# A change to a kernel

A Trainium2 kernel in Tile for eight cores. Each change is traced through the code before it is run; then its result is given, and at the end why.

## The inputs

From the reference program:

~~~python
kernel_name = 'mk_adj_preln_d1_adj_r2_330335'
_drawn_inputs = setup_float32
def setup_float32(seed: int=0):
    np.random.seed(seed)
    _w = jnp.asarray
    def _rec_inputs():
        import jax
        import jax.numpy as jnp
        _gk = jax.random.key(0)
        x = -0.003407 + 1.001 * jax.random.normal(jax.random.fold_in(_gk, 1), (64, 128, 128), jnp.float32)
        _a = jax.random.bernoulli(jax.random.fold_in(_gk, 2), 0.015625, (64, 128, 128))
        _a = jnp.logical_or(_a, jnp.swapaxes(_a, -1, -2))
        _a = jnp.logical_or(_a, jnp.eye(128, dtype=bool))
        _af = _a.astype(jnp.float32)
        _af = _af * jax.random.uniform(jax.random.fold_in(_gk, 3), (64, 128, 128), jnp.float32, 0.05, 1)
        adj = _af
        return (x, adj)
    x, adj = _rec_inputs()
    def _L0_gnn_setup():
        import jax, jax.numpy as jnp
        import numpy as np
        B, S, H, HID = (1, 512, 128, 128)
        LN_EPS = 1e-05
        def _layernorm(y, gamma, beta):
            mu = jnp.mean(y, axis=-1, keepdims=True)
            var = jnp.mean(jnp.square(y - mu), axis=-1, keepdims=True)
            return (y - mu) * jax.lax.rsqrt(var + LN_EPS) * gamma + beta
        key = jax.random.key(0)
        ks = jax.random.split(key, 8)
        x = jax.random.normal(ks[0], (B, S, H), dtype=jnp.float32)
        adj = jax.random.uniform(ks[1], (B, S, S), dtype=jnp.float32)
        W1 = jax.random.normal(ks[2], (2 * H, HID), dtype=jnp.float32) / np.sqrt(2 * H)
        b1 = jnp.zeros((HID,), dtype=jnp.float32)
        W2 = jax.random.normal(ks[3], (HID, HID), dtype=jnp.float32) / np.sqrt(HID)
        b2 = jnp.zeros((HID,), dtype=jnp.float32)
        gamma = jnp.ones((HID,), dtype=jnp.float32)
        beta = jnp.zeros((HID,), dtype=jnp.float32)
        return {'x': x, 'adj': adj, 'W1': W1, 'b1': b1, 'W2': W2, 'b2': b2, 'gamma': gamma, 'beta': beta}
    _L0_gnn_all = _L0_gnn_setup()
    _L0_gnn_in = {k: v for k, v in _L0_gnn_all.items() if k in ('W1', 'b1', 'W2', 'b2', 'gamma', 'beta')}
    del _L0_gnn_all
    return {'x': x, 'adj': adj, 'L0_gnn_W1': _L0_gnn_in['W1'], 'L0_gnn_b1': _L0_gnn_in['b1'], 'L0_gnn_W2': _L0_gnn_in['W2'], 'L0_gnn_b2': _L0_gnn_in['b2'], 'L0_gnn_gamma': _L0_gnn_in['gamma'], 'L0_gnn_beta': _L0_gnn_in['beta']}
def setup_float32(seed=0):
    import zlib
    import numpy as np
    out = dict(_drawn_inputs(seed))
    spreads = {'L0_gnn_b1': (0.0, 0.1),
     'L0_gnn_b2': (0.0, 0.1),
     'L0_gnn_gamma': (1.0, 0.2),
     'L0_gnn_beta': (0.0, 0.1)}
    factors = {}
    for name, (base, spread) in spreads.items():
        noise = np.random.default_rng([zlib.crc32(name.encode()), seed]).standard_normal(out[name].shape)
        drawn = base * np.exp(spread * noise) if base else spread * noise
        out[name] = jnp.asarray(drawn.astype(out[name].dtype))
    for name, factor in factors.items():
        out[name] = (out[name] * factor).astype(out[name].dtype)
    return out
def setup_inputs():
    return {k: jnp.asarray(v).astype(jnp.bfloat16) for k, v in setup_float32(0).items()}
~~~

## The kernel

This version passes the check below. Parts that the changes do not touch are left out, as marked.

~~~python
from contextlib import ExitStack
from concourse import bass, mybir
from concourse.bass import MemoryType
from concourse.libnrt import PhysicalAddress
from concourse.replica_groups import get_dma_mask_from_physical, logical_to_physical_core_id
BF = mybir.dt.bfloat16
F32 = mybir.dt.float32
I32 = mybir.dt.int32
U16 = mybir.dt.uint16
ALU = mybir.AluOpType
ACT = mybir.ActivationFunctionType
AX = mybir.AxisListType
LN_EPS = 1e-5
class Plan:
    SLOTS = {"O": 2, "B": 2, "W": 1, "V": 1}
    def __init__(self):
        self.tasks, self.done = {}, {}
    def given(self, name, at):
        self.done[name] = ("-", at)
    def add(self, name, eng, dur, fn, deps=(), alloc=None, frees=None, lag=0.0, due=None,
            quiet=None, alt=None):
        assert name not in self.tasks, name
        self.tasks[name] = dict(name=name, eng=eng, dur=dur, fn=fn, deps=list(deps), alloc=alloc, frees=frees,
                                lag=lag, due=due, quiet=quiet, alt=alt)
    def order(self, start):
# ... lines 26 to 34 left out
        def latest(n):
            if n not in late:
                t = tasks[n]
                end = min([latest(m) - (0.13 if tasks[m]["eng"] == t["eng"] else 0.2) for m in succ[n]]
                          + [1e3 if t["due"] is None else t["due"]])
                late[n] = end - t["dur"] - t["lag"]
            return late[n]
# ... lines 42 to 46 left out
        while left:
# ... lines 48 to 73 left out
            self.done[n] = t["eng"], at + t["dur"] + t["lag"]
            if t["alloc"]:
                rings[t["alloc"]].pop(0)
            if t["frees"]:
                rings[t["frees"]].append(at + t["dur"] + 0.2)
            seq.append(t)
        return seq
def input_shard_spec():
    c = ("core_a", "core_b", "hbm")
    return {"x": (c, None, None), "adj": (c, None, None)}
def kernel(tc, ins, outs):
# ... lines 85 to 87 left out
    gamma, beta = ins["L0_gnn_gamma"], ins["L0_gnn_beta"]
    out = outs[0]
    NB, T = 8, 6
    V = 16 - T
    BIG = float(1 << 23)
    NORM = [(0, 2), (2, 4), (4, 8)]
    NP = NB // 2
    with ExitStack() as es:
        const = es.enter_context(tc.sbuf_pool(name="const", bufs=1))
        work = es.enter_context(tc.sbuf_pool(name="work", bufs=4))
        deep = es.enter_context(tc.sbuf_pool(name="deep", bufs=10))
        keep = es.enter_context(tc.sbuf_pool(name="keep", bufs=10))
        dram = es.enter_context(tc.tile_pool(name="dram", bufs=1, space=MemoryType.DRAM))
        psb = es.enter_context(tc.psum_pool(name="psb", bufs=2))
        pso = es.enter_context(tc.psum_pool(name="pso", bufs=2))
        ps1 = es.enter_context(tc.psum_pool(name="ps1", bufs=1))
        def ctile(name, shape, dt):
            return const.tile(shape, dt, name=name)
        xs = ctile("xs", [128, NB, 130], BF)
        x_sb = xs[:, :, 0:128]
        a_sb = ctile("a_sb", [128, NB, 128], BF)
        w1_sb = ctile("w1_sb", [128, 2, 128], BF)
        w2_sb = ctile("w2_sb", [128, 128], BF)
        rows = ctile("rows", [128, 3, 128], BF)
        cols = ctile("cols", [128, 2], BF)
        for n, (lo, hi) in enumerate(NORM):
            nc.sync.dma_start(out=x_sb[:, lo:hi, :], in_=x[lo:hi].rearrange("b i h -> i b h"))
            eng = nc.scalar if n < 2 else nc.sync
            eng.dma_start(out=a_sb[:, lo:hi, :], in_=adj[lo:hi].rearrange("b i j -> i b j"))
            if n == 0:
# ... lines 118 to 121 left out
        pZ = ps1.tile([128, 512], F32, name="pZ", tag="V")
        for _ in range(9):
            nc.tensor.matmul(pZ[:], lhsT=zeros[:, 0:128], rhs=zeros[:], start=True, stop=True)
        def iota(t, pattern, base, cm):
            nc.gpsimd.iota(t[:], pattern=pattern, base=base, channel_multiplier=cm,
                           allow_small_or_imprecise_dtypes=True)
        jrow = ctile("jrow", [128, 128], F32)
        iota(jrow, [[-1, 128]], (1 << 23) + 127, 0)
        ident = ctile("ident", [128, 128], BF)
        nc.gpsimd.memset(ident[:], 0.0)
        nc.gpsimd.affine_select(out=ident[:], in_=ident[:], compare_op=ALU.not_equal, fill=1.0,
                                base=0, pattern=[[-1, 128]], channel_multiplier=1)
        jcol = ctile("jcol", [128, 1], F32)
# ... lines 135 to 137 left out
        nc.gpsimd.dma_start(out=cols[:, 1:2], in_=b2[:].unsqueeze(1))
        for n, v in enumerate((gamma, beta)):
            nc.gpsimd.dma_start(out=rows[:, 1 + n, :], in_=v[:].partition_broadcast(128))
        ecol = ctile("ecol", [128, 1], F32)
# ... lines 142 to 146 left out
        nc.gpsimd.affine_select(out=tri[:], in_=tri[:], compare_op=ALU.is_ge, fill=0.0,
                                base=0, pattern=[[1, 128]], channel_multiplier=-1)
        fld = ctile("fld", [128, NB, 2, 17], BF)
        nc.gpsimd.memset(fld[:], 0.0)
        H = ctile("H", [128, NB, 129], BF)
        nc.gpsimd.memset(H[:, :, 0:1], 1.0)
        every = ctile("every", [128, 8, NP, 256], BF)
        last = ctile("last", [128, 1], BF)
        nc.gpsimd.memset(last[:], 0.0)
        nc.gpsimd.affine_select(out=last[:], in_=last[:], compare_op=ALU.not_equal, fill=-1.0,
                                base=-127, pattern=[[0, 1]], channel_multiplier=1)
        eps = ctile("eps", [128, 1], F32)
        nc.vector.memset(eps[:], LN_EPS)
# ... lines 160 to 163 left out
        key = ctile("key", [128, NB, 128], F32)
        key2 = ctile("key2", [128, NB, 128], F32)
        mx = ctile("mx", [128, NB, 16], F32)
        sh = ctile("sh", [128, NB, 16], I32)
        sh16 = sh[:].bitcast(U16).rearrange("p b (t c) -> p b t c", c=2)
        adjs = sh[:].bitcast(BF).rearrange("p b (t c) -> p b t c", c=2)[:, :, :, 1]
        sa = ctile("sa", [128, NB], BF)
        saT = ctile("saT", [128, 128], BF)
        nc.vector.memset(saT[:], 0.0)
        betas = ctile("betas", [128, NB, 128], BF)
        nz = ctile("nz", [128, NB, 128], BF)
        over = ctile("over", [128, NB], BF)
        flag = ctile("flag", [1, 2], F32)
        flag_i = ctile("flag_i", [1, 1], I32)
        def jr(b, t):
            return fld[:, b, 0, t:t + 1]
        plan = Plan()
        add = plan.add
# ... lines 182 to 184 left out
        def fields(name, sl, ss, deps):
            m = (sl.stop - sl.start) * 0.005
            def shift():
                nc.vector.tensor_scalar(sh[:, sl, ss], mx[:, sl, ss].bitcast(I32), 9, None,
                                        op0=ALU.logical_shift_left)
            def place():
                nc.vector.tensor_copy(fld[:, sl, 0, ss], sh16[:, sl, ss, 0])
            add(f"sh{name}", "DVE", 0.07 + m, shift, deps)
            add(f"keys{name}", "DVE", 0.07 + m, place, [f"sh{name}"])
        def norm(g):
            lo, hi = NORM[g]
            m = hi - lo
            st = work.tile([128, 4, 6], F32, name="st")
            mv = work.tile([128, 4, 2], F32, name="mv")
            rs = work.tile([128, 2, 4], F32, name="rs")
            xn = work.tile([128, 4, 128], BF, name="xn")
            pT, pH = [None], {}
            def stats():
                for n in range(m):
                    nc.vector.bn_stats(st[:, n, :], x_sb[:, lo + n, :])
                for n in range(m):
                    nc.vector.bn_aggr(mv[:, n, :], st[:, n, :])
            def root():
                nc.scalar.activation(rs[:, 0, 0:m], mv[:, 0:m, 1], ACT.Sqrt, bias=eps[:])
            def inverse():
                nc.vector.reciprocal(rs[:, 0, 0:m], rs[:, 0, 0:m])
            def scale():
                nc.vector.scalar_tensor_tensor(rs[:, 1, 0:m], mv[:, 0:m, 0], -1.0, rs[:, 0, 0:m],
                                               op0=ALU.mult, op1=ALU.mult)
            def apply(n, eng):
                if eng == "ACT":
                    nc.scalar.activation(xn[:, n, :], x_sb[:, lo + n, :], ACT.Identity,
                                         scale=rs[:, 0, n:n + 1], bias=rs[:, 1, n:n + 1])
                else:
                    nc.gpsimd.tensor_scalar(xn[:, n, :], x_sb[:, lo + n, :], rs[:, 0, n:n + 1],
                                            rs[:, 1, n:n + 1], op0=ALU.mult, op1=ALU.add)
            def turn():
                pT[0] = pso.tile([128, 4, 128], BF, name="pT", tag="O")
                for n in range(m):
                    nc.tensor.transpose(pT[0][:, n, :], xn[:, n, :], ident[:])
            def relu():
                nc.scalar.activation(hT[:, lo:hi, :], pT[0][:, 0:m, :], ACT.Relu)
            def project(q):
                pH[q] = psb.tile([128, 2, 2, 128], F32, name="pH", tag="B")
                for n in range(2):
                    nc.tensor.matmul(pH[q][:, n], lhsT=hT[:, lo + q + n, :], rhs=w1_sb[:], start=True, stop=True)
            def keep_h(q, eng):
                if eng == "ACT":
                    nc.scalar.activation(hh[:, lo + q:lo + q + 2], pH[q][:], ACT.Copy)
                else:
                    nc.vector.tensor_copy(hh[:, lo + q:lo + q + 2], pH[q][:])
            def keys():
                nc.vector.scalar_tensor_tensor(key[:, lo:hi, :], a_sb[:, lo:hi, :].bitcast(U16), 128.0,
                                               jrow[:].unsqueeze(1).to_broadcast([128, m, 128]),
                                               op0=ALU.mult, op1=ALU.add)
# ... lines 240 to 256 left out
            def nonzero():
                nc.gpsimd.tensor_scalar(nz[:, lo:hi, :], a_sb[:, lo:hi, :].bitcast(U16), 0.0, None, op0=ALU.is_gt)
# ... lines 259 to 261 left out
        def indices(lo, hi):
            n = (hi - lo) * T
            jf = work.tile([128, 4 * T], BF, name="jf")
            jT = work.tile([4 * T, 128], BF, name="jT")
            jd = dram.tile([4 * T, 128], BF, name=f"jd{lo}")
            pJ = [None]
            def pack():
                nc.vector.tensor_copy(jf[:, 0:n].rearrange("p (b t) -> p b t", t=T), fld[:, lo:hi, 0, 0:T])
            def turn():
                pJ[0] = pso.tile([128, 128], BF, name="pJ", tag="O")
                nc.tensor.transpose(pJ[0][0:n, :], jf[:, 0:n], ident[:])
            def take():
                nc.scalar.activation(jT[0:n, :], pJ[0][0:n, :], ACT.Copy)
            def put():
                nc.sync.dma_start(out=jd[0:n, :], in_=jT[0:n, :])
            def spread(b):
                units[b].jb = keep.tile([128, T, 128], BF, name="jB")
                nc.sync.dma_start(out=units[b].jb[:].rearrange("p t i -> p (t i)"),
                                  in_=jd[(b - lo) * T:(b - lo + 1) * T, :]
                                  .rearrange("t i -> (t i)").partition_broadcast(128))
# ... lines 282 to 287 left out
        w2c = ctile("w2c", [128, 128], BF)
        w2g = ctile("w2g", [128, 129], BF)
        nc.gpsimd.memset(w2g[:, 128:129], 0.0)
        b2g = ctile("b2g", [128, 128], F32)
        b1c = ctile("b1c", [128, 1], F32)
        b2c = ctile("b2c", [128, 1], F32)
        m2 = ctile("m2", [128, 2], F32)
        add("m0", "DVE", 0.2, lambda: nc.vector.reduce_sum(m2[:, 0:1], w2_sb[:], axis=AX.X), ["w2"])
        add("m1", "DVE", 0.2, lambda: nc.vector.reduce_sum(m2[:, 1:2], rows[:, 0, :], axis=AX.X), ["rb"])
        add("m2", "DVE", 0.07, lambda: nc.vector.tensor_scalar(m2[:], m2[:], 1.0 / 128, None, op0=ALU.mult),
            ["m0", "m1"])
        add("w2c", "DVE", 0.16, lambda: nc.vector.tensor_scalar(w2c[:], w2_sb[:], m2[:, 0:1], None,
                                                                op0=ALU.subtract), ["m2"])
        def fold():
            nc.gpsimd.tensor_tensor(w2g[:, 0:128], w2c[:], rows[:, 1, :], op=ALU.mult)
            nc.gpsimd.tensor_scalar(b2g[:], rows[:, 0, :], m2[:, 1:2], None, op0=ALU.subtract)
            nc.gpsimd.tensor_tensor(b2g[:], b2g[:], rows[:, 1, :], op=ALU.mult)
        add("b1c", "Pool", 0.12, lambda: nc.gpsimd.tensor_copy(b1c[:], cols[:, 0:1]), ["cols"])
        add("b2c", "Pool", 0.26, lambda: nc.gpsimd.tensor_scalar(b2c[:], cols[:, 1:2], m2[:, 1:2], None,
                                                                 op0=ALU.subtract), ["w2c", "cols"])
        add("fold", "Pool", 1.4, fold, ["w2c", "gb"])
        class Unit:
            def __init__(self, n, jcols, pre, aw, sw=None):
                self.n, self.jcols, self.pre_mm, self.aw, self.sw = n, jcols, pre, aw, sw
                self.jb = None
            def A(self):
                self.jb = pso.tile([128, 8, 128], BF, name="pA", tag="O")
                for t in range(self.n):
                    nc.tensor.transpose(self.jb[:, t, :], self.jcols(t).to_broadcast([128, 128]), ident[:])
            def onehot(self, eng="DVE"):
                n = self.n
                self.P = deep.tile([128, 8, 128], BF, name="P")
                (nc.vector if eng == "DVE" else nc.gpsimd).tensor_scalar(self.P[:, 0:n, :], self.jb[:, 0:n, :], jcol[:], None, op0=ALU.is_equal)
            def pre(self):
                self.pP = psb.tile([128, 8, 128], F32, name="pP", tag="B")
                for lo in range(0, self.n, 4):
                    self.pre_mm(self.pP, self.P, lo, min(lo + 4, self.n))
            def relu(self, eng):
                n = self.n
                self.h = deep.tile([128, 8, 128], BF, name="h")
                if eng == "ACT":
                    nc.scalar.activation(self.h[:, 0:n, :], self.pP[:, 0:n, :], ACT.Relu, bias=b1c[:])
                else:
                    nc.vector.tensor_scalar(self.h[:, 0:n, :], self.pP[:, 0:n, :], b1c[:], 0.0,
                                            op0=ALU.add, op1=ALU.max)
            def y(self):
                self.pY = psb.tile([128, 8, 128], F32, name="pY", tag="B")
                for lo in range(0, self.n, 4):
                    hi = min(lo + 4, self.n)
                    nc.tensor.matmul(self.pY[:, lo:hi, :], lhsT=w2c[:], rhs=self.h[:, lo:hi, :],
                                     start=True, stop=True)
            def square(self):
                n = self.n
                self.sq = deep.tile([128, 8, 128], BF, name="sq")
                nc.scalar.activation(self.sq[:, 0:n, :], self.pY[:, 0:n, :], ACT.Square, bias=b2c[:])
            def var(self):
                self.pV = ps1.tile([128, 8], F32, name="pV", tag="V")
                for t in range(self.n):
                    nc.tensor.matmul(self.pV[:, t:t + 1], lhsT=self.sq[:, t, :], rhs=ones[:],
                                     start=True, stop=True)
            def std(self):
                self.sd = deep.tile([128, 8], F32, name="sd")
                nc.scalar.activation(self.sd[:, 0:self.n], self.pV[:, 0:self.n], ACT.Sqrt, bias=eps[:])
            def inverse(self):
                nc.vector.reciprocal(self.sd[:, 0:self.n], self.sd[:, 0:self.n])
            def weigh(self):
                n = self.n
                self.w = deep.tile([128, 8], BF, name="w")
                if self.sw is None:
                    nc.vector.tensor_tensor(self.w[:, 0:n], self.aw, self.sd[:, 0:n], op=ALU.mult)
                else:
                    with nc.allow_low_precision("the factor of b2, rounded as the weights are"):
                        nc.vector.scalar_tensor_tensor(self.w[:, 0:n], self.aw, 1.0, self.sd[:, 0:n], op0=ALU.mult,
                                                       op1=ALU.mult, accum_out=self.sw)
            def spread(self):
                self.pW = ps1.tile([128, 8, 128], BF, name="pW", tag="W")
                for t in range(self.n):
                    nc.tensor.transpose(self.pW[:, t, :], self.w[:, t:t + 1].to_broadcast([128, 128]), ident[:])
            def weighted(self):
                n = self.n
                self.wh = deep.tile([128, 8, 128], BF, name="wh")
                nc.vector.tensor_tensor(self.wh[:, 0:n, :], self.pW[:, 0:n, :], self.h[:, 0:n, :], op=ALU.mult)
        E = ctile("E", [128, NB, 128], BF)
        ET = ctile("ET", [128, NB, 128], BF)
        Y2 = ctile("Y2", [128, NB, 130], BF)
        sel = ctile("sel", [128, 4, NB, V], F32)
        F = ctile("F", [128, NB, 2, V + 1], F32)
# ... lines 375 to 378 left out
        def edges(sl):
# ... lines 380 to 382 left out
            def valid():
                nc.vector.tensor_scalar(sel[:, 0, sl], mx[:, sl, T:16], BIG + 128, None, op0=ALU.is_ge)
            def counts():
                with nc.allow_low_precision("integers below 17"):
                    nc.vector.reduce_sum(c2[:, sl], sel[:, 0, sl], axis=AX.X)
            def values():
                nc.scalar.activation(fld[:, sl, 1, T:16], adjs[:, sl, T:16], ACT.Copy)
            def prefix():
                ps["E"] = pso.tile([128, 4, 128], F32, name="pE", tag="O")
                for n, b in enumerate(range(lo, hi)):
                    nc.tensor.matmul(ps["E"][:, n, :], lhsT=c2[:, b:b + 1].to_broadcast([128, 128]), rhs=tri[:],
                                     start=True, stop=True)
            def steps():
                nc.vector.tensor_scalar(H[:, sl, 1:129], ps["E"][:], ecol[:], None, op0=ALU.is_le)
            def before():
                ps["o"] = pso.tile([128, 4], F32, name="pO2", tag="O")
                nc.tensor.matmul(ps["o"][:], lhsT=tri[:], rhs=c2[:, sl], start=True, stop=True)
            def first():
                nc.vector.tensor_tensor(fld[:, sl, 0, 16], ps["o"][:], c2[:, sl], op=ALU.subtract)
            def rows_of(eng):
                (nc.vector if eng == "DVE" else nc.gpsimd).tensor_tensor(ET[:, sl], H[:, sl, 0:128], H[:, sl, 1:129], op=ALU.subtract)
            def turn():
                ps["T"] = pso.tile([128, 4, 128], BF, name="pE2", tag="O")
                for n, b in enumerate(range(lo, hi)):
                    nc.tensor.transpose(ps["T"][:, n, :], ET[:, b, :], ident[:])
            def take():
                nc.scalar.activation(E[:, sl], ps["T"][:], ACT.Copy)
            def fetch():
                ps["F"] = pso.tile([128, 4, 2, V + 1], F32, name="pF", tag="O")
                for n, b in enumerate(range(lo, hi)):
                    nc.tensor.matmul(ps["F"][:, n], lhsT=E[:, b, :], rhs=fld[:, b, :, T:17], start=True, stop=True)
            def take_f():
                nc.scalar.activation(F[:, sl], ps["F"][:], ACT.Copy)
            def entries():
                nc.vector.tensor_scalar(rk[:, sl], F[:, sl, 0, V], -1.0, ecol[:], op0=ALU.mult, op1=ALU.add)
            def places():
                nc.vector.tensor_tensor(sel[:, 1, sl], vrow[:].unsqueeze(1).to_broadcast([128, m, V]),
                                        rk[:, sl].unsqueeze(2).to_broadcast([128, m, V]), op=ALU.is_equal)
            def columns():
                nc.vector.tensor_tensor(sel[:, 2, sl], sel[:, 1, sl], F[:, sl, 0, 0:V], op=ALU.mult)
            def column():
                with nc.allow_low_precision("7-bit integers, times 512"):
                    nc.vector.reduce_sum(jv[:, sl], sel[:, 2, sl], axis=AX.X)
            def values_of():
                nc.vector.tensor_tensor(sel[:, 3, sl], sel[:, 1, sl], F[:, sl, 1, 0:V], op=ALU.mult)
            def value():
                nc.vector.reduce_sum(av[:, sl], sel[:, 3, sl], axis=AX.X)
# ... lines 430 to 447 left out
            add(f"ent{k}", "DVE", 0.11, column, [f"js{k}"])
            add(f"as{k}", "DVE", 0.11, values_of, [f"pl{k}"])
            add(f"av{k}", "DVE", 0.11, value, [f"as{k}"])
        def slot_unit(b):
            def pre(pP, P, lo, hi):
                nc.tensor.matmul(pP[:, lo:hi, :], lhsT=w1_sb[:, 0, :],
                                 rhs=hT[:, b, :].unsqueeze(1).to_broadcast([128, hi - lo, 128]),
                                 start=True, stop=False)
                nc.tensor.matmul(pP[:, lo:hi, :], lhsT=hh[:, b, 1, :], rhs=P[:, lo:hi, :],
                                 start=False, stop=True)
            return Unit(T, lambda t: jr(b, t), pre, adjs[:, b, 0:T], xs[:, b, 128:129])
        def edge_unit(lo, hi):
            def pre(pP, P, t0, t1):
                for t in range(t0, t1):
                    nc.tensor.matmul(pP[:, t, :], lhsT=hh[:, lo + t, 0, :], rhs=E[:, lo + t, :],
                                     start=True, stop=False)
                    nc.tensor.matmul(pP[:, t, :], lhsT=hh[:, lo + t, 1, :], rhs=P[:, t, :],
                                     start=False, stop=True)
            return Unit(hi - lo, lambda t: jv[:, lo + t:lo + t + 1], pre, av[:, lo:hi])
        mine = ctile("mine", [128, NP, 256], BF)
        def stage(name, u, jdep, hdeps, adep):
            n = u.n
            f = n / 6
            if jdep.startswith("jB"):
                add(f"hot{name}", "DVE", 0.33, u.onehot, [jdep], alt=("Pool", 2.17))
            else:
                add(f"A{name}", "PE", 0.107 * n, u.A, [jdep], alloc="O")
                add(f"hot{name}", "DVE", 0.53 * f + 0.04, u.onehot, [f"A{name}"], frees="O")
            add(f"pre{name}", "PE", 0.213 * n, u.pre, [f"hot{name}"] + hdeps, alloc="B")
            add(f"relu{name}", "ACT", 0.24 + 0.09 * n, u.relu, [f"pre{name}", "b1c"], frees="B",
                alt=("DVE", 0.1 + 0.138 * n))
            add(f"y{name}", "PE", 0.107 * n, u.y, [f"relu{name}", "w2c"], alloc="B")
            add(f"sq{name}", "ACT", 0.24 + 0.09 * n, u.square, [f"y{name}", "b2c"], frees="B")
            add(f"var{name}", "PE", 0.1, u.var, [f"sq{name}"], alloc="V")
            add(f"std{name}", "ACT", 0.15, u.std, [f"var{name}"], frees="V")
            add(f"sdi{name}", "DVE", 0.09, u.inverse, [f"std{name}"])
            add(f"weigh{name}", "DVE", 0.07, u.weigh, [f"sdi{name}", adep])
            add(f"pW{name}", "PE", 0.107 * n, u.spread, [f"weigh{name}"], alloc="W")
            add(f"wh{name}", "DVE", 0.1 + 0.37 * f, u.weighted, [f"pW{name}"], frees="W")
        out_v = (out[:, :, :].rearrange("(r k c) i l -> r k (c i l)", r=8, k=NP)
                 .rearrange("r k (p f) -> p r k f", p=128))
        units = {b: slot_unit(b) for b in range(NB)}
        units["a"], units["b"] = edge_unit(0, 4), edge_unit(4, 8)
        for g in range(len(NORM)):
            norm(g)
        indices(2, 4)
        indices(4, 8)
        for b in range(NB):
            add(f"rep{b}", "DVE", 0.203,
                lambda b=b: nc.vector.match_replace(key2[:, b, :], mx[:, b, 0:8], key[:, b, :], 0.0), [f"max{b}"])
            add(f"sec{b}", "DVE", 0.203, lambda b=b: nc.vector.max(mx[:, b, 8:16], key2[:, b, :]), [f"rep{b}"])
        edges(slice(0, 4))
        edges(slice(4, 8))
        def row_sums():
            with nc.allow_low_precision("the factor of beta, rounded as adj is"):
                nc.vector.reduce_sum(sa[:], adjs[:, :, :], axis=AX.X)
        ps_s = [None]
        def turn_s():
            ps_s[0] = pso.tile([128, 128], BF, name="pS", tag="O")
            nc.tensor.transpose(ps_s[0][0:NB, :], sa[:], ident[:])
        def beta_blocks():
            nc.gpsimd.affine_select(out=betas[:], in_=rows[:, 2, :].unsqueeze(1).to_broadcast([128, NB, 128]),
                                    compare_op=ALU.is_equal, fill=0.0, base=0, pattern=[[-1, NB], [0, 128]],
                                    channel_multiplier=1)
# ... lines 512 to 520 left out
        for name, lo in (("a", 0), ("b", 4)):
            u = units[name]
            stage(name, u, f"ent{lo}", [f"E{lo}"] + [hsrc[b] for b in range(lo, lo + 4)], f"av{lo}")
            def project(u=u):
                u.pY2 = pso.tile([128, 4, 128], F32, name="pY2", tag="O")
                for t in range(4):
                    nc.tensor.matmul(u.pY2[:, t, :], lhsT=u.wh[:, t, :], rhs=w2g[:, 0:128], start=True, stop=True)
            add(f"yw{name}", "DVE", 0.07,
                lambda u=u, lo=lo: nc.vector.tensor_copy(Y2[:, lo:lo + 4, 128], u.w[:, 0:4]), [f"weigh{name}"])
            add(f"pY2{name}", "PE", 0.427, project, [f"wh{name}", "fold"], alloc="O")
            add(f"Y2{name}", "ACT", 0.48,
                lambda u=u, lo=lo: nc.scalar.activation(Y2[:, lo:lo + 4, 0:128], u.pY2[:], ACT.Copy),
                [f"pY2{name}"], frees="O")
        ps_f = [None]
        def tally():
            ps_f[0] = pso.tile([128, 2, NB], F32, name="pFl", tag="O")
            nc.tensor.matmul(ps_f[0][0:1, 0], lhsT=ones[:], rhs=over[:], start=True, stop=True)
            nc.tensor.matmul(ps_f[0][0:1, 1], lhsT=last[:], rhs=H[:, :, 128], start=True, stop=True)
        def halve(n):
            nc.gpsimd.tensor_tensor(nz[:, :, 0:n], nz[:, :, 0:n], nz[:, :, n:2 * n], op=ALU.add)
        for n in (64, 32, 16, 8, 4, 2, 1):
            add(f"half{n}", "Pool", 0.1 + 0.023 * n, lambda n=n: halve(n),
                [f"half{2 * n}"] if n < 64 else [f"nz{g}" for g in range(len(NORM))])
        add("over", "Pool", 0.2, lambda: nc.gpsimd.tensor_scalar(over[:], nz[:, :, 0], 17.0, None, op0=ALU.is_ge),
            ["half1"])
        add("tally", "PE", 0.1, tally, ["over", "H0", "H4"], alloc="O")
        add("flag", "DVE", 0.07, lambda: nc.vector.tensor_reduce(flag[:, 0:1], ps_f[0][0:1], axis=AX.XY, op=ALU.add),
            ["tally"], frees="O")
        add("flag_i", "DVE", 0.07, lambda: nc.vector.tensor_scalar(flag_i[:], flag[:, 0:1], 128.0, 128.0 * NB,
                                                                   op0=ALU.mult, op1=ALU.add), ["flag"])
        add("branch", "PE", 0.5, None, ["flag_i", "hh0", "hh2", "hh4", "hh6", "fold", "saT", "betas", "ET0", "ET4"],
            quiet="O")
        def long_way():
            def one(name, shape, dt):
                return const.tile(shape, dt, name=name)
            k1, k2 = one("k1", [128, 128], F32), one("k2", [128, 128], F32)
            top, shf = one("top", [128, 8], F32), one("shf", [128, 8], I32)
            shf16 = shf[:].bitcast(U16).rearrange("p (t c) -> p t c", c=2)
            shfa = shf[:].bitcast(BF).rearrange("p (t c) -> p t c", c=2)
            hT1, hj1 = one("hT1", [128, 128], BF), one("hj1", [128, 128], BF)
            jr1, P1 = one("jr1", [128, 8], BF), one("P1", [128, 8, 128], BF)
            wt, wb = one("wt", [128, 2, 8], F32), one("wb", [128, 8], BF)
# ... lines 563 to 570 left out
            def bank(dt, *shape):
                return pso.tile([128, *shape], dt, name="pL", tag="O")
# ... lines 573 to 584 left out
            with tc.For_i(0, NB) as b:
# ... lines 586 to 591 left out
                with tc.For_i(0, rounds) as r:
# ... lines 593 to 620 left out
                    for t in range(8):
                        nc.tensor.transpose(pW[:, t, :], wb[:, t:t + 1].to_broadcast([128, 128]), ident[:])
                    nc.vector.tensor_tensor(g1[:], pW[:], h1[:], op=ALU.mult)
                    pO = bank(F32, 128)
                    for t in range(8):
                        nc.tensor.matmul(pO[:], lhsT=g1[:, t, :], rhs=w2g[:, 0:128], start=(t == 0), stop=(t == 7))
                    nc.vector.tensor_tensor(acc[:], acc[:], pO[:], op=ALU.add)
                    nc.vector.scalar_tensor_tensor(acc[:], b2g[:], sums[:, 0:1], acc[:], op0=ALU.mult, op1=ALU.add)
                    nc.vector.scalar_tensor_tensor(acc[:], rows[:, 2, :], sums[:, 1:2], acc[:], op0=ALU.mult,
                                                   op1=ALU.add)
                    nc.vector.match_replace(k2[:], top[:], k1[:], 0.0)
                    nc.vector.max(top[:], k2[:])
                    nc.vector.tensor_copy(k1[:], k2[:])
                nc.vector.tensor_copy(x_sb[:, one_b, :], acc[:].unsqueeze(1))
            nc.vector.memset(ET[:], 0.0)
        pO = {}
        def gather(b):
            u, k, c = units[b], b // 2, b % 2
            if not c:
                pO[k] = pso.tile([128, 2, 129], F32, name="pO", tag="O")
            for s in (0, 1):
                o = pO[k][64 * c:64 * c + 64, s, :]
                nc.tensor.matmul(o, lhsT=ET[:, b, s::2], rhs=Y2[:, b, 0:129], start=True, stop=False)
                nc.tensor.matmul(o[:, 0:128], lhsT=saT[:, s::2], rhs=betas[:, b, :], start=False, stop=False)
                nc.tensor.matmul(o, lhsT=ident[:, s::2], rhs=xs[:, b, 0:129], start=False, stop=False)
                for t in range(T):
                    nc.tensor.matmul(o, lhsT=u.wh[:, t, s::2], rhs=w2g[:], start=False, stop=(t == T - 1))
        def finish(k):
            for s in (0, 1):
                nc.vector.scalar_tensor_tensor(mine[:, k, 128 * s:128 * s + 128], b2g[:], pO[k][:, s, 128:129],
                                               pO[k][:, s, 0:128], op0=ALU.mult, op1=ALU.add)
        for b in range(NB):
            e = "ab"[b // 4]
            add(f"pO{b}", "PE", 2.1, lambda b=b: gather(b),
                [f"wh{b}", f"Y2{e}", f"yw{e}", "fold", "saT", "betas", "branch"] + ([f"pO{b - 1}"] if b % 2 else []),
                alloc=None if b % 2 else "O")
        for k in range(NP):
            add(f"mine{k}", "DVE", 0.54, lambda k=k: finish(k), [f"pO{2 * k + 1}"], frees="O")
        def idle():
            z = ps1.tile([128, 512], F32, name="pZ", tag="V")
            nc.tensor.matmul(z[:], lhsT=zeros[:, 0:128], rhs=zeros[:], start=True, stop=True)
        for n in range(10):
            add(f"zz{n}", "PE", 0.427, idle, alloc="V", frees="V")
        cc = None
        def send(n):
            for arm in tc.SwitchCoreId([mybir.EngineType.Pool]):
                rank = arm.logical % 8
                if rank:
                    dst = logical_to_physical_core_id(arm.logical - rank, arm.node_id_4, trn_type="TRN2")
                    pa = PhysicalAddress.from_phys(dst)
                    cc.remote_dma(every[:, rank, n, :], mine[:, n, :],
                                  remote_sem=cc.sems[n], pid=pa.pnc, routing_id=pa.rid,
                                  dma_engine_mask=get_dma_mask_from_physical(arm.pa.phys, dst))
                else:
                    if n == 0:
                        cc.wait_entry_barrier(synchronizes=[every[:]])
                    inc = 0
                    for lg in range(1, 8):
                        src = logical_to_physical_core_id(arm.logical + lg, arm.node_id_4, trn_type="TRN2")
                        inc += get_dma_mask_from_physical(src, arm.pa.phys).bit_count()
                    cc.wait_inc(cc.sems[n], inc, acquire=[every[:, :, n, :]])
            nc.sync.dma_start(out=out_v[:, 0, n], in_=mine[:, n, :])
            nc.sync.dma_start(out=out_v[:, 1:8, n], in_=every[:, 1:8, n, :])
        for n in range(NP):
            add(f"send{n}", "Pool", 0.7, lambda n=n: send(n),
                [f"mine{n}"] + ([f"send{n - 1}"] if n else [f"clear{r}" for r in range(1, 8)]), due=33 + 4 * (n + 1))
        E_ = mybir.EngineType
        es.enter_context(tc.manual_schedule(engines={E_.DVE, E_.PE, E_.Activation, E_.Pool}))
        ORDER = """
            stats0 key0 root0 max1 inv0 max0 scale0 key1 xn0_0 rep0 max2 zz7 clear6 xn0_1 max3 sec0 clear4
            stats2 zz1 pT0 clear1 zz6 hT0 nz2 zz2 pH0 sh1 m1 zz3 root2 keys1 rep3 hh0 jf2 zz9 inv2 sec3 pJ2
            scale2 rep1 zz4 jT2 stats1 xn2_0* xn2_3 zz0 jd2 xn2_2* xn2_1 sec1 zz5 m0 root1 nz1 sh0 rep2 pT2
            keys0 zz8 inv1 sec2 hT2 A0 scale1 clear5 ok0 sh_0 cnt0 xn1_0* keys_0 xn1_1 hot0 jB2 pE0 val0 clear7
            pH6 H0 pH4 jB3 b1c hh6 clear2 pT1 m2 key2 hh4 ET0* pre0 hT1 w2c max6 max7 pO20 A1 rep6 relu0 o20 pH2
            rep7 b2c hot1 pE20 clear3 hh2 y0 hot3 betas E0 max4 pre1 sec6 sq0 rep4 max5 sec4 pF0 sh2 sec7 F0
            relu1 keys2 var0 hot2 pre3 jf4 nz0 rk0 rep5 std0 pl0 pJ4 sec5 y1 sdi0 jT4 ok4 half64 relu3 weigh0
            cnt4 jd4 js0 pW0 sh_4 ent0 sa pO24 pE4 sq1 o24 y3 wh0 Aa H4 half32 sq3 var1 pre2 hota jB5 half16
            std1 val4 ET4 pS var3 prea jB7 relu2 half8 sdi1 keys_4 as0 half4 weigh1 av0 pE24 half2 jB6 half1
            relua* pW1 over std3 E4 fold y2 jB4 sdi3 wh1 saT pF4 sq2 tally ya weigh3 flag hot5 pW3 flag_i sqa
            hot7 var2 pre5 wh3 F4 std2 hot6* rk4 pre7 sdi2 relu5* vara branch relu7 y5 stda pl4 pre6 sdia js4
            sq5 as4 weigha av4 ywa ent4 weigh2 pWa hot4 relu6 Ab wha var5 y7 hotb std5 pY2a sq7 pW2 sdi5 weigh5
            preb wh2 Y2a var7 pre4 relub pW5 std7 relu4 sdi7 yb wh5 pO0 sqb weigh7 varb y4 stdb pW7 sdib sq4
            weighb pO1 ywb wh7 pWb mine0 var4 y6 std4 pO2 whb sq6 send0 sdi4 weigh4 pW4 pY2b wh4 pO3 Y2b var6
            pO4 mine1 std6 sdi6 send1 weigh6 pW6 pO5 wh6 pO6 mine2 send2 pO7 mine3 send3""".split()
        seq = [(n.rstrip("*"), n.endswith("*")) for n in ORDER]
        assert sorted(n for n, _ in seq) == sorted(plan.tasks)
        def run(name, other):
            t = plan.tasks[name]
            t["fn"](*([t["alt"][0] if other else t["eng"]] if t["alt"] else []))
        cut = [n for n, _ in seq].index("branch")
        for t in seq[:cut]:
            run(*t)
        way = nc.values_load(flag_i[0:1, 0:1])
        with tc.If(way > 0):
            long_way()
        with tc.collective(replica_groups=[list(range(8))], shared_outs=[every[:]], sems=NP) as cc:
            for t in seq[cut + 1:]:
                run(*t)
~~~

## The check

Each version is built for the chip and then run in the instruction-level simulator with its race detector on. The run must end, and the outputs must be finite and agree with the reference within bounds. A version can fail by a data race, a semaphore race, a deadlock, NaN or inf, wrong values, a read of memory that it has not written, or a refusal by the build. The simulator fills memory that was never written with NaN and refuses most reads of bytes that still belong to an earlier tile. Tile gives a tile its slot at its first write; tiles of one tag take their slots in the order in which the code first writes them, while other ready work may be reordered; a deadlock over slots is found when the kernel is built.

## Change 1, to the kernel above

~~~diff
--- before.py
+++ after.py
@@ -91,7 +91,7 @@
     V = 16 - T
     BIG = float(1 << 23)
     NORM = [(0, 2), (2, 4), (4, 8)]
-    NP = NB // 2
+    SEND = [(0, 2), (2, 4), (4, 6), (6, 7), (7, 8)]
     with ExitStack() as es:
         const = es.enter_context(tc.sbuf_pool(name="const", bufs=1))
         work = es.enter_context(tc.sbuf_pool(name="work", bufs=4))
@@ -150,7 +150,7 @@
         nc.gpsimd.memset(fld[:], 0.0)
         H = ctile("H", [128, NB, 129], BF)
         nc.gpsimd.memset(H[:, :, 0:1], 1.0)
-        every = ctile("every", [128, 8, NP, 256], BF)
+        every = ctile("every", [128, 8, NB, 128], BF)
         last = ctile("last", [128, 1], BF)
         nc.gpsimd.memset(last[:], 0.0)
         nc.gpsimd.affine_select(out=last[:], in_=last[:], compare_op=ALU.not_equal, fill=-1.0,
@@ -464,7 +464,7 @@
                     nc.tensor.matmul(pP[:, t, :], lhsT=hh[:, lo + t, 1, :], rhs=P[:, t, :],
                                      start=False, stop=True)
             return Unit(hi - lo, lambda t: jv[:, lo + t:lo + t + 1], pre, av[:, lo:hi])
-        mine = ctile("mine", [128, NP, 256], BF)
+        mine = ctile("mine", [128, NB, 128], BF)
         def stage(name, u, jdep, hdeps, adep):
             n = u.n
             f = n / 6
@@ -484,8 +484,7 @@
             add(f"weigh{name}", "DVE", 0.07, u.weigh, [f"sdi{name}", adep])
             add(f"pW{name}", "PE", 0.107 * n, u.spread, [f"weigh{name}"], alloc="W")
             add(f"wh{name}", "DVE", 0.1 + 0.37 * f, u.weighted, [f"pW{name}"], frees="W")
-        out_v = (out[:, :, :].rearrange("(r k c) i l -> r k (c i l)", r=8, k=NP)
-                 .rearrange("r k (p f) -> p r k f", p=128))
+        out_v = out[:, :, :].rearrange("(r b) i l -> i r b l", r=8)
         units = {b: slot_unit(b) for b in range(NB)}
         units["a"], units["b"] = edge_unit(0, 4), edge_unit(4, 8)
         for g in range(len(NORM)):
@@ -548,8 +547,8 @@
             ["tally"], frees="O")
         add("flag_i", "DVE", 0.07, lambda: nc.vector.tensor_scalar(flag_i[:], flag[:, 0:1], 128.0, 128.0 * NB,
                                                                    op0=ALU.mult, op1=ALU.add), ["flag"])
-        add("branch", "PE", 0.5, None, ["flag_i", "hh0", "hh2", "hh4", "hh6", "fold", "saT", "betas", "ET0", "ET4"],
-            quiet="O")
+        add("branch", "PE", 0.5, None, ["flag_i", "hh0", "hh2", "hh4", "hh6", "fold", "saT", "betas", "ET0", "ET4"]
+            + [f"clear{r}" for r in range(1, 8)], quiet="O")
         def long_way():
             def one(name, shape, dt):
                 return const.tile(shape, dt, name=name)
@@ -635,27 +634,21 @@
             nc.vector.memset(ET[:], 0.0)
         pO = {}
         def gather(b):
-            u, k, c = units[b], b // 2, b % 2
-            if not c:
-                pO[k] = pso.tile([128, 2, 129], F32, name="pO", tag="O")
-            for s in (0, 1):
-                o = pO[k][64 * c:64 * c + 64, s, :]
-                nc.tensor.matmul(o, lhsT=ET[:, b, s::2], rhs=Y2[:, b, 0:129], start=True, stop=False)
-                nc.tensor.matmul(o[:, 0:128], lhsT=saT[:, s::2], rhs=betas[:, b, :], start=False, stop=False)
-                nc.tensor.matmul(o, lhsT=ident[:, s::2], rhs=xs[:, b, 0:129], start=False, stop=False)
-                for t in range(T):
-                    nc.tensor.matmul(o, lhsT=u.wh[:, t, s::2], rhs=w2g[:], start=False, stop=(t == T - 1))
-        def finish(k):
-            for s in (0, 1):
-                nc.vector.scalar_tensor_tensor(mine[:, k, 128 * s:128 * s + 128], b2g[:], pO[k][:, s, 128:129],
-                                               pO[k][:, s, 0:128], op0=ALU.mult, op1=ALU.add)
+            u = units[b]
+            pO[b] = o = pso.tile([128, 129], F32, name="pO", tag="O")
+            nc.tensor.matmul(o[:], lhsT=ET[:, b, :], rhs=Y2[:, b, 0:129], start=True, stop=False)
+            nc.tensor.matmul(o[:, 0:128], lhsT=saT[:], rhs=betas[:, b, :], start=False, stop=False)
+            nc.tensor.matmul(o[:], lhsT=ident[:], rhs=xs[:, b, 0:129], start=False, stop=False)
+            for t in range(T):
+                nc.tensor.matmul(o[:], lhsT=u.wh[:, t, :], rhs=w2g[:], start=False, stop=(t == T - 1))
+        def finish(b):
+            nc.vector.scalar_tensor_tensor(mine[:, b, :], b2g[:], pO[b][:, 128:129], pO[b][:, 0:128],
+                                           op0=ALU.mult, op1=ALU.add)
         for b in range(NB):
             e = "ab"[b // 4]
-            add(f"pO{b}", "PE", 2.1, lambda b=b: gather(b),
-                [f"wh{b}", f"Y2{e}", f"yw{e}", "fold", "saT", "betas", "branch"] + ([f"pO{b - 1}"] if b % 2 else []),
-                alloc=None if b % 2 else "O")
-        for k in range(NP):
-            add(f"mine{k}", "DVE", 0.54, lambda k=k: finish(k), [f"pO{2 * k + 1}"], frees="O")
+            add(f"pO{b}", "PE", 1.0, lambda b=b: gather(b),
+                [f"wh{b}", f"Y2{e}", f"yw{e}", "fold", "saT", "betas", "branch"], alloc="O")
+            add(f"mine{b}", "DVE", 0.27, lambda b=b: finish(b), [f"pO{b}"], frees="O")
         def idle():
             z = ps1.tile([128, 512], F32, name="pZ", tag="V")
             nc.tensor.matmul(z[:], lhsT=zeros[:, 0:128], rhs=zeros[:], start=True, stop=True)
@@ -663,12 +656,13 @@
             add(f"zz{n}", "PE", 0.427, idle, alloc="V", frees="V")
         cc = None
         def send(n):
+            lo, hi = SEND[n]
             for arm in tc.SwitchCoreId([mybir.EngineType.Pool]):
                 rank = arm.logical % 8
                 if rank:
                     dst = logical_to_physical_core_id(arm.logical - rank, arm.node_id_4, trn_type="TRN2")
                     pa = PhysicalAddress.from_phys(dst)
-                    cc.remote_dma(every[:, rank, n, :], mine[:, n, :],
+                    cc.remote_dma(every[:, rank, lo:hi, :], mine[:, lo:hi, :],
                                   remote_sem=cc.sems[n], pid=pa.pnc, routing_id=pa.rid,
                                   dma_engine_mask=get_dma_mask_from_physical(arm.pa.phys, dst))
                 else:
@@ -678,30 +672,31 @@
                     for lg in range(1, 8):
                         src = logical_to_physical_core_id(arm.logical + lg, arm.node_id_4, trn_type="TRN2")
                         inc += get_dma_mask_from_physical(src, arm.pa.phys).bit_count()
-                    cc.wait_inc(cc.sems[n], inc, acquire=[every[:, :, n, :]])
-            nc.sync.dma_start(out=out_v[:, 0, n], in_=mine[:, n, :])
-            nc.sync.dma_start(out=out_v[:, 1:8, n], in_=every[:, 1:8, n, :])
-        for n in range(NP):
+                    cc.wait_inc(cc.sems[n], inc, acquire=[every[:, :, lo:hi, :]])
+            nc.sync.dma_start(out=out_v[:, 0, lo:hi], in_=mine[:, lo:hi, :])
+            for b in range(lo, hi):
+                nc.sync.dma_start(out=out_v[:, 1:8, b], in_=every[:, 1:8, b, :])
+        for n, (lo, hi) in enumerate(SEND):
             add(f"send{n}", "Pool", 0.7, lambda n=n: send(n),
-                [f"mine{n}"] + ([f"send{n - 1}"] if n else [f"clear{r}" for r in range(1, 8)]), due=33 + 4 * (n + 1))
+                [f"mine{b}" for b in range(lo, hi)] + ([f"send{n - 1}"] if n else [f"clear{r}" for r in range(1, 8)]), due=33 + 2 * hi)
         E_ = mybir.EngineType
         es.enter_context(tc.manual_schedule(engines={E_.DVE, E_.PE, E_.Activation, E_.Pool}))
         ORDER = """
-            stats0 key0 root0 max1 inv0 max0 scale0 key1 xn0_0 rep0 max2 zz7 clear6 xn0_1 max3 sec0 clear4
-            stats2 zz1 pT0 clear1 zz6 hT0 nz2 zz2 pH0 sh1 m1 zz3 root2 keys1 rep3 hh0 jf2 zz9 inv2 sec3 pJ2
-            scale2 rep1 zz4 jT2 stats1 xn2_0* xn2_3 zz0 jd2 xn2_2* xn2_1 sec1 zz5 m0 root1 nz1 sh0 rep2 pT2
-            keys0 zz8 inv1 sec2 hT2 A0 scale1 clear5 ok0 sh_0 cnt0 xn1_0* keys_0 xn1_1 hot0 jB2 pE0 val0 clear7
-            pH6 H0 pH4 jB3 b1c hh6 clear2 pT1 m2 key2 hh4 ET0* pre0 hT1 w2c max6 max7 pO20 A1 rep6 relu0 o20 pH2
-            rep7 b2c hot1 pE20 clear3 hh2 y0 hot3 betas E0 max4 pre1 sec6 sq0 rep4 max5 sec4 pF0 sh2 sec7 F0
-            relu1 keys2 var0 hot2 pre3 jf4 nz0 rk0 rep5 std0 pl0 pJ4 sec5 y1 sdi0 jT4 ok4 half64 relu3 weigh0
-            cnt4 jd4 js0 pW0 sh_4 ent0 sa pO24 pE4 sq1 o24 y3 wh0 Aa H4 half32 sq3 var1 pre2 hota jB5 half16
-            std1 val4 ET4 pS var3 prea jB7 relu2 half8 sdi1 keys_4 as0 half4 weigh1 av0 pE24 half2 jB6 half1
-            relua* pW1 over std3 E4 fold y2 jB4 sdi3 wh1 saT pF4 sq2 tally ya weigh3 flag hot5 pW3 flag_i sqa
-            hot7 var2 pre5 wh3 F4 std2 hot6* rk4 pre7 sdi2 relu5* vara branch relu7 y5 stda pl4 pre6 sdia js4
-            sq5 as4 weigha av4 ywa ent4 weigh2 pWa hot4 relu6 Ab wha var5 y7 hotb std5 pY2a sq7 pW2 sdi5 weigh5
-            preb wh2 Y2a var7 pre4 relub pW5 std7 relu4 sdi7 yb wh5 pO0 sqb weigh7 varb y4 stdb pW7 sdib sq4
-            weighb pO1 ywb wh7 pWb mine0 var4 y6 std4 pO2 whb sq6 send0 sdi4 weigh4 pW4 pY2b wh4 pO3 Y2b var6
-            pO4 mine1 std6 sdi6 send1 weigh6 pW6 pO5 wh6 pO6 mine2 send2 pO7 mine3 send3""".split()
+            stats0 key0 root0 max0 inv0 rep0 scale0 key1 xn0_1 stats1 zz6 nz1 xn0_0 max3 root1 stats2 zz9 clear4
+            pT0 zz4 hT0 nz2 zz5 pH0 inv1 rep3 zz0 root2 scale1 key2 hh0 zz8 xn1_0* inv2 zz2 max6 xn1_1 scale2
+            max2 zz7 xn2_1* max1 xn2_0 rep2 pT1 zz3 xn2_2* sh1 xn2_3 sh0 keys1 sec0 hT1 zz1 b1c jf2 max5 clear5
+            pJ2 keys0 pT2 sec3 clear3 jT2 sec2 pH2 rep1 hT2 A1 jd2 nz0 rep6 sec1 hh2 sec6 pH4 hot1 A0 half64 hh4
+            pH6 sh_0 ok0 hot0 val0 hh6 pre1 jB2 cnt0 keys_0 m1 m0 half32 pE0 jB3 max4 relu1 pre0 m2 H0 half16
+            pO20 w2c half8 relu0 o20 ET0 y1 b2c rep4 fold pE20 max7 sq1 sec4 y0 sh2 rep7 keys2 sec7 E0 jf4 hot2
+            var1 half4 pJ4 rep5 sq0 clear6 hot3 pF0 pre2 betas sec5 F0 ok4 std1 sh_4 pre3 jT4 cnt4 sa relu2 sdi1
+            jd4 rk0 keys_4 pl0 pO24 var0 weigh1 pE4 js0 relu3 o24 y2 ent0 as0 H4 clear1 Aa sq2 pW1 half2 half1
+            hota over y3 ET4* jB4 av0 std0 wh1 tally val4 prea sq3 jB5 sdi0 flag weigh0 var2 flag_i pS relua*
+            pW0 jB7 std2 saT clear2 var3 pE24 wh0 jB6 clear7 std3 ya E4 sdi2 sdi3 weigh2 weigh3 sqa hot4 branch
+            pF4 pW3 vara pre4 hot5 hot7* stda wh3 F4 pre5 relu4 sdia rk4 weigha pl4 ywa pWa js4 as4 relu5 ent4
+            y4 wha Ab av4 hot6* sq4 pY2a hotb y5 pW2 Y2a var4 preb wh2 std4 sq5 pO0 sdi4 relub* pO1 mine0 weigh4
+            yb mine1 pW4 sqb pO2 send0 wh4 varb pre6 mine2 stdb sdib weighb pO3 ywb relu6 pWb mine3 var5 pre7
+            whb std5 send1 sdi5 weigh5 pY2b relu7* pW5 Y2b y6 wh5 pO4 sq6 pO5 mine4 var6 y7 mine5 std6 sdi6 sq7
+            send2 weigh6 pW6 var7 wh6 std7 sdi7 pO6 weigh7 pW7 mine6 wh7 send3 pO7 mine7 send4""".split()
         seq = [(n.rstrip("*"), n.endswith("*")) for n in ORDER]
         assert sorted(n for n, _ in seq) == sorted(plan.tasks)
         def run(name, other):
@@ -713,6 +708,6 @@
         way = nc.values_load(flag_i[0:1, 0:1])
         with tc.If(way > 0):
             long_way()
-        with tc.collective(replica_groups=[list(range(8))], shared_outs=[every[:]], sems=NP) as cc:
+        with tc.collective(replica_groups=[list(range(8))], shared_outs=[every[:]], sems=len(SEND)) as cc:
             for t in seq[cut + 1:]:
                 run(*t)
~~~

### Trace

1. The diff, hunk by hunk.
 - `NP` goes and `SEND = [(0, 2), (2, 4), (4, 6), (6, 7), (7, 8)]` comes.
 - `every` becomes [128, 8, 8, 128] and `mine` [128, 8, 128], with the same bytes per partition as before (16384 and 2048).
 - `out_v` becomes `"(r b) i l -> i r b l"`.
 - `branch` gains the seven clears as plan dependencies.
 - `gather` makes one PSUM tile [128, 129] F32 per block (tag O), and `finish` makes one DVE instruction per block. There are now eight `pO` and eight `mine` tasks.
 - `send` slices lo:hi and stores `every` per block. There are five sends, with `sems=len(SEND)`.
 - `ORDER` is new.

2. Layout. Before, `ET[:, b, s::2]` put row 2p+s on partition p. Now `ET[:, b, :]`, `saT[:]`, `ident[:]` and `u.wh[:, t, :]` put row i on partition i, so mine[i, b, l] is row i of block b. `out_v` splits 64 as r=8, b=8, partition i. `out_v[:, 0, 0:2]` is [128, 2, 128] against `mine[:, 0:2, :]`, [128, 2, 128]. For n=3 both are [128, 1, 128]. `out_v[:, 1:8, 7]` is [128, 7, 128], matching `every[:, 1:8, 7, :]`. The eight blocks are each stored once for rank 0 and once for ranks 1 to 7. The shapes and rows agree.

3. Does the accumulation in `pO` hold? The first matmul has `start=True` over all 128 partitions and columns 0 to 128, so each bit is cleared and then set. The `betas` matmul adds to columns 0:128, and the `ident` and six `w2g` matmuls add to 0:129. The tile is 516 bytes, inside one bank, and one group is open in that tile. By the Trainium skill's page on PSUM, `first_mm` clears the whole bank over the quadrants written; no other group lives there, because the old second group at s=1 is gone. All M=128 partitions are named. This is simpler than what it replaces, and sound.

4. `finish` operands: in0 `b2g` is in SBUF, the scalar `pO[b][:, 128:129]` and in1 `pO[b][:, 0:128]` are in PSUM, and the output is BF in SBUF. The PSUM page allows one PSUM tensor input and does not count pointer scalars. Legal. Column 128 holds the Y2 column written by `yw`, plus `xs[:, b, 128]` written by `weigh` through `accum_out`, plus zeros from `w2g[:, 128:129]`. In ORDER `ywa` and `weigh0` stand before `pO0`, and `ywb` and `weigh4` before `pO4`.

5. Is ORDER complete? Sends 0 to 4, mine 0 to 7, pO 0 to 7, zz 0 to 9 and clears 4, 5, 3, 6, 1, 2, 7 are present. hot, weigh, sdi, std, pW and wh each appear for 0 to 7, a and b (`pW2` follows `y5`; `wh2` follows `preb`). The printed assertion holds for the visible names.

6. Could a reader stand before its writer, since Tile takes dependencies from the written order?
 - Head: `max3` follows `key1`, `max6` follows `key2`, `sh0` follows `max0` and `max1`, `sh1` follows `max3` and `max2`, `sh2` follows `max5`, `max6`, `max4` and `max7`.
 - Middle: `sh_0` follows sec0, 3, 2 and 1; `sh_4` follows sec6, 4, 7 and 5; `sa` follows both. `half64` follows all three nz. `tally` follows `over`, `H0` and `H4`. `b2c` and `fold` follow `w2c`, and `sq1` follows `b2c`.
 - Edges: ent0 then Aa, av0 then weigha, ent4 then Ab, av4 then weighb. Their task lists are partly left out; what is printed agrees.
 - Tail: `wh7 send3 pO7 mine7 send4`, with `Y2b` before `pO4`.
 None is inverted.

7. Slots of tag O (two). In order: pT0, pT1, pJ2, pT2, A1, A0, pE0, pO20, pE20, pJ4, pF0, pO24, pE4, Aa, tally, pS, pE24, pF4, then after the branch Ab, pY2a, pO0, pO1, pO2, pO3, pY2b, pO4 to pO7.
 Correction: pF4 stands just after `branch`, not before it. For each tile an earlier entry releases the one two earlier: jT2 for A1, hT2 for A0, E0 for pF0, o24 for Aa, hota for pS, saT for pF4, E4 for Ab, F4 for pY2a, hotb for pO0, Y2a for pO1, mine0 for pO2, mine1 for pO3, mine2 for pY2b, mine3 for pO4, Y2b for pO5, mine4 for pO6, mine5 for pO7. All stand earlier. At `branch` the last two, pS and pE24, have been taken by `saT` and `E4`, so O is quiet for `pL`.

8. Tag B: pH0, pH2, pH4, pH6, pre1, pre0, y1, y0, pre2, pre3, y2, y3, prea, ya, pre4, pre5, y4, y5, preb, yb, pre6, pre7, y6, y7. Samples of the entry that releases the one two earlier: relu1 for y1, sq1 for pre2, sq0 for pre3, sq2 for prea, sq3 for ya, sqa for pre5, sq4 for preb, sq5 for yb, sqb for pre7, relu7 for y7. Each stands earlier.
 Tag V: `std0` comes before `var2`, `std2` before `var3`, `std6` before `var7`, and the zz tiles before `var1`.
 Tag W: `wh1` before `pW0`, `wha` before `pW2`, `wh4` before `pWb`, `whb` before `pW5`, `wh6` before `pW7`. One list in which everything needed stands earlier leaves no cycle among the four engines.

9. Starred entries: `hot7*` and `hot6*` run on Pool and read jB in SBUF, which GpSimd may touch. `relub*` and `relu7*` run on DVE from PSUM. `ET4*` reads H in SBUF. The alternatives of `xn` and `ET` are partly left out.

10. Does `long_way` meet moved work? It rewrites `x_sb` and zeroes ET; the only readers after the branch are the gathers, and `pE24`, which reads ET, stands before the branch. `hT`, `hh`, `fold`, `saT` and `betas` all stand before it. Its body is partly left out.

11. Transfers. `cc.sems[n]` for n=0..4 exists with five semaphores. Each rank above 0 issues one `remote_dma` per n, and rank 0 expects the sum of seven mask bit counts on that n's own semaphore, so no round can fill another's count. Source and destination are [128, 2, 128] or [128, 1, 128]. The acquire covers `every[:, :, lo:hi, :]`, and the stores that follow read exactly b in lo:hi, so they are ordered behind it. The ranges are disjoint.

12. Could a clear collide with an arriving row, or a store on ranks 1 to 7 read unwritten bytes? clear7, the last, stands before `branch`, outside the collective, and `wait_entry_barrier(synchronizes=[every[:]])` remains at n=0. The clears' bodies are left out; they cover r=1..7 by name. No Pool compute follows send0, so the blocked Pool on rank 0 delays nothing that other cores need.

13. Stores now write 256-byte runs. The DMA page puts this below the 512 B line rate, with read-modify-write; that is a cost, and the Trainium skill does not say neighbouring rows are harmed.

14. Weighing: no fault found. The riskiest new access is the per-block store from `every`, closed by `cc.wait_inc(cc.sems[n], inc, acquire=[every[:, :, lo:hi, :]])`. What remains is a use of `NP` in an unseen line. The forecast is a pass.

Verdict before the run: it passes the check (chance of passing: 90 in 100).

### Result

The version passed the check.

## Why change 1 passed

A near version failed with a data race:

~~~text
concourse.bass_interp.WorkerRaceCondition: Worker process crashed during simulation: 1 (exit code 1)
Worker 1 raised bass_rust.RaceCondition: Multi-core race on every_168: prior op issued by core 0, current op issued by core 1 (detected on core 0)
WRITE(every_168) without proper synchronization with prior op WRITE(every_168) which is core 0 Pool instruction #53, but this WRITE is only synchronized with core 0 Pool instructions through #51.
Prior Instruction I-857 :  PL Memset out=[dt.int32@every_168_set+512:[[4096, 128], [1, 512]]] mode=Const constant=0  update:S[Pool_88]+=2 layer=timed_kernel
[cut]
~~~

From that version to this one:

~~~diff
--- before.py
+++ after.py
@@ -548,6 +548,6 @@
         add("flag_i", "DVE", 0.07, lambda: nc.vector.tensor_scalar(flag_i[:], flag[:, 0:1], 128.0, 128.0 * NB,
                                                                    op0=ALU.mult, op1=ALU.add), ["flag"])
-        add("branch", "PE", 0.5, None, ["flag_i", "hh0", "hh2", "hh4", "hh6", "fold", "saT", "betas", "ET0", "ET4"],
-            quiet="O")
+        add("branch", "PE", 0.5, None, ["flag_i", "hh0", "hh2", "hh4", "hh6", "fold", "saT", "betas", "ET0", "ET4"]
+            + [f"clear{r}" for r in range(1, 8)], quiet="O")
         def long_way():
             def one(name, shape, dt):
@@ -683,19 +683,19 @@
         es.enter_context(tc.manual_schedule(engines={E_.DVE, E_.PE, E_.Activation, E_.Pool}))
         ORDER = """
-            stats0 key0 root0 max0 inv0 rep0 scale0 max1 xn0_0 stats1 zz9 clear7 xn0_1 sh0 m1 nz0 root1 sec0 zz7
-            key1 pT0 zz4 inv1 hT0 max2 clear3 m0 zz5 scale1 pH0 key2 betas xn1_1* zz3 hh0 max3 zz0 max4 sh1 zz6
-            xn1_0* max7 keys1 rep3 zz2 jf2 pT1 sec3 pJ2 zz1 m2 hT1 rep2 nz1 w2c jT2 sec2 pH2 max6 jd2 zz8 keys0
-            b2c rep6 hh2 A0 rep1 b1c clear4 sec6 A1 sec1 fold hot0 hot1 pre0 jB3 ok0 sh_0 cnt0 nz2 keys_0 jB2
-            val0 pre1 rep7 relu0 max5 sec7 sh2 rep5 pO20 pE0 keys2 relu1 o20 sec5 y0 H0 clear5 sq0 jf4 y1 hot3*
-            ET0 pJ4 rep4 sq1 pE20 hot2 var0 sec4 pre2 stats2 std0 E0 var1 jT4 pF0 half64 std1 sdi0 jd4 ok4 pre3
-            F0 weigh0 root2 cnt4 relu2 rk0 inv2 pl0 scale2 pW0 js0 as0 ent0 xn2_0* pE4 av0 half32 wh0 Aa relu3
-            y2 hota jB4 half16 H4 sq2 y3 jB6 xn2_3 pO24 sdi1 xn2_2 sq3 ET4 jB5 var2 prea o24 xn2_1 weigh1 sh_4
-            jB7 keys_4 clear2 val4 pE24 sa std2 relua* pT2 half8 E4 pW1 half4 sdi2 half2 var3 hT2 half1 ya wh1
-            over pS hot6* std3 saT weigh2 tally pH4 sqa flag pW2 hot5 flag_i pF4 hh4 sdi3 pH6 weigh3 wh2 vara F4
-            hh6 pre5 rk4 hot7 stda hot4* pl4 pre6 js4 as4 relu5 ent4 av4 sdia weigha Ab ywa relu6 pWa hotb y5
-            wha branch preb sq5 clear6 pY2a clear1 pW3 relub var5 pre4 wh3 std5 Y2a sdi5 yb weigh5 relu4* pO1
-            sqb pO0 mine1 varb y4 mine0 stdb pO2 sdib sq4 send0 weighb ywb pWb mine2 pO3 whb var4 pY2b mine3
-            std4 pW5 Y2b sdi4 send1 y6 weigh4 wh5 pre7 sq6 pW4 relu7 var6 pO5 wh4 std6 pO4 sdi6 mine5 weigh6 y7
-            mine4 pW6 sq7 send2 wh6 var7 pO6 std7 sdi7 weigh7 mine6 pW7 send3 wh7 pO7 mine7 send4""".split()
+            stats0 key0 root0 max0 inv0 rep0 scale0 key1 xn0_1 stats1 zz6 nz1 xn0_0 max3 root1 stats2 zz9 clear4
+            pT0 zz4 hT0 nz2 zz5 pH0 inv1 rep3 zz0 root2 scale1 key2 hh0 zz8 xn1_0* inv2 zz2 max6 xn1_1 scale2
+            max2 zz7 xn2_1* max1 xn2_0 rep2 pT1 zz3 xn2_2* sh1 xn2_3 sh0 keys1 sec0 hT1 zz1 b1c jf2 max5 clear5
+            pJ2 keys0 pT2 sec3 clear3 jT2 sec2 pH2 rep1 hT2 A1 jd2 nz0 rep6 sec1 hh2 sec6 pH4 hot1 A0 half64 hh4
+            pH6 sh_0 ok0 hot0 val0 hh6 pre1 jB2 cnt0 keys_0 m1 m0 half32 pE0 jB3 max4 relu1 pre0 m2 H0 half16
+            pO20 w2c half8 relu0 o20 ET0 y1 b2c rep4 fold pE20 max7 sq1 sec4 y0 sh2 rep7 keys2 sec7 E0 jf4 hot2
+            var1 half4 pJ4 rep5 sq0 clear6 hot3 pF0 pre2 betas sec5 F0 ok4 std1 sh_4 pre3 jT4 cnt4 sa relu2 sdi1
+            jd4 rk0 keys_4 pl0 pO24 var0 weigh1 pE4 js0 relu3 o24 y2 ent0 as0 H4 clear1 Aa sq2 pW1 half2 half1
+            hota over y3 ET4* jB4 av0 std0 wh1 tally val4 prea sq3 jB5 sdi0 flag weigh0 var2 flag_i pS relua*
+            pW0 jB7 std2 saT clear2 var3 pE24 wh0 jB6 clear7 std3 ya E4 sdi2 sdi3 weigh2 weigh3 sqa hot4 branch
+            pF4 pW3 vara pre4 hot5 hot7* stda wh3 F4 pre5 relu4 sdia rk4 weigha pl4 ywa pWa js4 as4 relu5 ent4
+            y4 wha Ab av4 hot6* sq4 pY2a hotb y5 pW2 Y2a var4 preb wh2 std4 sq5 pO0 sdi4 relub* pO1 mine0 weigh4
+            yb mine1 pW4 sqb pO2 send0 wh4 varb pre6 mine2 stdb sdib weighb pO3 ywb relu6 pWb mine3 var5 pre7
+            whb std5 send1 sdi5 weigh5 pY2b relu7* pW5 Y2b y6 wh5 pO4 sq6 pO5 mine4 var6 y7 mine5 std6 sdi6 sq7
+            send2 weigh6 pW6 var7 wh6 std7 sdi7 pO6 weigh7 pW7 mine6 wh7 send3 pO7 mine7 send4""".split()
         seq = [(n.rstrip("*"), n.endswith("*")) for n in ORDER]
         assert sorted(n for n, _ in seq) == sorted(plan.tasks)
~~~

The easiest thing to break is the clearing of `every`. Core 0's Pool clears each rank's slice, and later ranks 1 to 7 push into those slices with `cc.remote_dma(every[:, rank, lo:hi, :], ...)`. This version's `ORDER` has all seven clears before `branch`, and so before `with tc.collective(...)`, since only `seq[cut + 1:]` runs inside it.

The near version had `branch preb sq5 clear6 pY2a clear1`: two clears inside the collective. The message names a Memset at `every_168_set+512` over 512 int32. That is byte 2048, the start of rank 1's 2048-byte slice, so `clear1`. Core 1's write was ordered only through core 0 Pool #51, while the memset is #53.

`clear1` stood before `send0`, whose rank-0 arm calls `cc.wait_entry_barrier(synchronizes=[every[:]])`, so preceding that call in the text was not enough. Likely, readiness is signalled where the collective opens; that code is not printed.

The rule, that a local clear of rows which peers write must be ordered before those peers' writes, comes from the message. The line that acts is `ORDER`. The clears added to `branch` state the rule for the plan, but printed code never calls `plan.order`. The kernel before change 1 also had every clear ahead of `branch`.

On a chip. No chip run of this version is shown, and a pass in the simulator leaves that open.

The trace in hindsight. The forecast was right. Step 12 decided it: "clear7, the last, stands before `branch`, outside the collective", and the near version's clear6 and clear1 stand after it. The two `ORDER`s differ in many other places too, but the message names only `clear1`.

Recounted: tags O, B, V and W, 516 bytes, 2048 and 16384 bytes, 256-byte runs and five semaphores all agree. Step 2 is false for odd blocks in its account of the old layout: `pO[k][64 * c:64 * c + 64, s, :]` put their row 2p+s on partition 64+p. The new layout, on which its conclusion rests, is read correctly. Step 7's first list puts pF4 before the branch, and its own correction mends that. 

Step 12's "blocked Pool" is unsupported: `cc.wait_inc` holds no engine by default, and what the entry barrier holds is not printed. Step 9 omits `relua*`, which also runs on DVE. Step 14 ranked the per-block store above the clears, though its acquire argument stands.

Steps 6, 9, 10 and 12 lean partly on left-out lines. The pass settles step 14's doubt about a leftover `NP`, and step 5's completeness assertion.

To carry over. When a reordering moves local clears of a buffer that peers write remotely, check that every clear is issued before the collective opens; standing ahead of the first send and its entry-barrier call did not order it here.
